# A change to a kernel

A Trainium2 kernel in raw Bass. Each change is traced through the code before it is run; then its result is given, and at the end why.

## The inputs

The reference program's inputs, by name, type and shape:

~~~text
x: float32 [32, 64, 128]
ctx_1024: float32 [32, 1601, 128]
mask_BxS2_bf1: bool [32, 1601]
L0_xattn_self_out_w: float32 [128, 128]
L0_xattn_self_out_b: float32 [128]
L0_xattn_cross_in_w: float32 [384, 128]
L0_xattn_cross_in_b: float32 [384]
L0_xattn_cross_out_w: float32 [128, 128]
L0_xattn_cross_out_b: float32 [128]
L0_xattn_ln1_g: float32 [128]
L0_xattn_ln1_b: float32 [128]
L0_xattn_ln2_g: float32 [128]
L0_xattn_ln2_b: float32 [128]
L0_xattn_ln3_g: float32 [128]
L0_xattn_ln3_b: float32 [128]
L0_xattn_ffn_w1: float32 [512, 128]
L0_xattn_ffn_b1: float32 [512]
L0_xattn_ffn_w2: float32 [128, 512]
L0_xattn_ffn_b2: float32 [128]
L0_attn_Wq: float32 [128, 128]
L0_attn_Wk: float32 [128, 128]
L0_attn_Wv: float32 [128, 128]
L0_attn_Wo: float32 [128, 128]
L0_attn_fmq_w: float32 [16, 16]
L0_attn_fmq_b: float32 [16]
L0_attn_fmk_w: float32 [16, 16]
L0_attn_fmk_b: float32 [16]
L0_attn_rms_w: float32 [16]
L0_ffn_Wr: float32 [128, 8]
L0_ffn_br: float32 [8]
L0_ffn_W1: float32 [8, 128, 192]
L0_ffn_b1: float32 [8, 192]
L0_ffn_W2: float32 [8, 192, 128]
L0_ffn_b2: float32 [8, 128]
L1_xattn_Wq: float32 [1024, 128]
L1_xattn_Wkv: float32 [2048, 128]
L1_xattn_Wout: float32 [128, 1024]
L1_xattn_b_out: float32 [128]
L1_attn_wq: float32 [128, 128]
L1_attn_bq: float32 [128]
L1_attn_wk: float32 [128, 128]
L1_attn_bk: float32 [128]
L1_attn_wv: float32 [128, 128]
L1_attn_bv: float32 [128]
L1_attn_wg: float32 [128, 128]
L1_attn_bg: float32 [128]
L1_attn_wo: float32 [128, 128]
L1_attn_bo: float32 [128]
L1_attn_wd: float32 [16, 128]
L1_attn_bd: float32 [16]
L1_attn_gamma: float32 [128]
L1_attn_beta: float32 [128]
L1_ffn_Wr: float32 [128, 8]
L1_ffn_br: float32 [8]
L1_ffn_W1: float32 [8, 128, 512]
L1_ffn_b1: float32 [8, 512]
L1_ffn_W2: float32 [8, 128, 512]
L1_ffn_b2: float32 [8, 512]
L1_ffn_W3: float32 [8, 512, 128]
L1_ffn_b3: float32 [8, 128]
~~~

## The kernel

This version passes the check below. Parts that the changes do not touch are left out, as marked.

~~~python
from contextlib import ExitStack
import numpy as np
import concourse.bass as bass
from concourse import mybir
P = 128
B, L, D = 32, 64, 128
S = 1601
PAIRS = B // 2
G = 4
GROUPS = PAIRS // G
H = 16
HD = D // H
HP = H // 2
LH = 8
LD = D // LH
XD = 64
HR = 32
HV = HD + 1
# ... lines 19 to 53 left out
R_ITEMS = [("self_out_b", D), ("ln3_g", D), ("ln3_b", D), ("rms", D), ("x_b", D), ("a_bv", D), ("a_bg", D),
           ("a_bd", H), ("a_bo", D), ("a_g", D), ("a_b", D), ("br1", E), ("br2", E)]
R_AT, R_N = layout(R_ITEMS)
# ... lines 57 to 113 left out
def build(nc, A, out, stages=STAGES):
    ctx = ExitStack()
    with ctx:
        c = Shared()
        c.nc, c.A, c.out = nc, A, out
        c.sem = lambda name: ctx.enter_context(nc.semaphore(name))
        sb = lambda name, shape, dt=F32: ctx.enter_context(nc.sbuf_tensor(name, shape, dt))
        c.ps = ctx.enter_context(nc.psum_tensor("banks", [P, 8, 512], F32))
        c.w = sb("weights", [P, W_N])
        c.r = sb("rows", [P, R_N])
        c.c = sb("consts", [P, C_N])
        c.x = sb("x", [P, PAIRS, D])
        c.y = sb("y", [P, PAIRS, D])
        c.xT = sb("xT", [P, PAIRS + 1, D])
# ... lines 128 to 140 left out
            return c.w[:, s + a:s + (n if b is None else b)]
        def R(name):
            s, n = R_AT[name]
            return c.r[:, s:s + n]
        def C(name, a=0, b=None):
# ... lines 146 to 152 stand in the diff
        left = stages + 1
        for n, segment in enumerate(segments):
            segment = segment[:left]
            left -= len(segment)
            sems = []
# ... lines 158 to 160 left out
            c.sem = new_sem
# ... lines 162 to 166 left out
def run_segment(c, parts, last):
    nc = c.nc
    before = []
    for m in parts:
        m.before, before = before, m.after
    with nc.Block() as block:
# ... lines 173 to 181 left out
        def _(sp):
            run("sp", sp)
            if last:
                for s, v in before:
                    sp.wait_ge(s, v)
# ... lines 187 to 189 left out
        def _(pe):
            run("pe", pe)
        @block.vector
        def _(dve):
            run("dve", dve)
        @block.scalar
        def _(act):
            run("act", act)
        @block.gpsimd
        def _(pool):
            run("pool", pool)
class Carver:
    def __init__(self, c):
        self.c, self.at = c, 0
    def f32(self, *shape):
        n = int(np.prod(shape))
        v = self.c.arena[:, self.at:self.at + n]
        self.at += n
        assert self.at <= self.c.ARENA, self.at
        if len(shape) > 1:
            names = "abcdef"[:len(shape)]
            v = v.rearrange(f"p ({' '.join(names)}) -> p {' '.join(names)}", **dict(zip(names[1:], shape[1:])))
        return v
    def bf16(self, *shape):
# ... lines 214 to 217 left out
        if len(shape) > 1:
            names = "abcdef"[:len(shape)]
            v = v.rearrange(f"p ({' '.join(names)}) -> p {' '.join(names)}", **dict(zip(names[1:], shape[1:])))
# ... lines 221 to 223 left out
def spread(ap, n, axis=2):
    if axis == 2:
        return ap.unsqueeze(2).to_broadcast([P, ap.shape[1], n])
    return ap.unsqueeze(1).to_broadcast([P, n, ap.shape[1]])
def setup(c):
    A = c.A
# ... lines 230 to 239 stand in the diff
        eng.memset(c.dec[:], -5.0 * LN2).then_inc(constant, 1)
# ... lines 241 to 252 stand in the diff
class Norm:
    def __init__(self, c, k, name, affine=None):
        self.c, self.affine = c, affine
        self.stats = k.f32(G, 6)
        self.mv = k.f32(G, 2)
        self.rstd = k.f32(G, 1)
        self.s_stats, self.s_mv, self.s_rstd = (c.sem(f"{name}_{n}") for n in ("stats", "mean_var", "rstd"))
        self.log = k.f32(G)
        self.s_log = c.sem(f"{name}_log")
        self.ready = c.sem(f"{name}_ready")
        if affine:
            self.s_n, self.s_g = c.sem(f"{name}_normed"), c.sem(f"{name}_scaled")
    def dve(self, eng, g, src, dst, wait=None):
        for j in range(G):
            if wait:
                wait(j)
            eng.bn_stats(self.stats[:, j, :], src(j)).then_inc(self.s_stats, 1)
        for j in range(G):
            eng.wait_ge(self.s_stats, nth(g, j))
            settle(self.c, eng)
            eng.bn_aggr(self.mv[:, j, :], self.stats[:, j, :]).then_inc(self.s_mv, 1)
        last = self.s_n if self.affine else self.ready
        for j in range(G):
            if j == 0:
                eng.wait_ge(self.s_rstd, g + 1)
            eng.tensor_scalar(dst(j), src(j), self.mv[:, j, 0:1], self.rstd[:, j, :], ALU.subtract,
                              ALU.mult).then_inc(last, 1)
        if self.affine:
            for j in range(G):
                eng.wait_ge(self.s_n, nth(g, j))
                eng.tensor_tensor(dst(j), dst(j), self.c.R(self.affine[0]), ALU.mult).then_inc(self.s_g, 1)
# ... lines 284 to 286 left out
    def act(self, eng, g):
        eng.wait_ge(self.s_mv, g * G + G)
        eng.activation(self.log, self.mv[:, :, 1], ACT.Ln, bias=self.c.eps[:, 0:1]).then_inc(self.s_log, 1)
        eng.wait_ge(self.s_log, g + 1)
        eng.activation(self.rstd[:, :, 0], self.log, ACT.Exp, scale=-0.5).then_inc(self.s_rstd, 1)
class Norms:
    def __init__(self, c, k, name):
        self.c = c
        self.stats, self.mv = k.f32(PAIRS, 6), k.f32(PAIRS, 2)
        self.var, self.rstd = k.f32(PAIRS), k.f32(PAIRS)
        self.s_stats, self.s_mv, self.s_var, self.s_rstd, self.ready = (
            c.sem(f"{name}_{n}") for n in ("stats", "mean_var", "var", "rstd", "normed"))
    def dve_stats(self, eng, src):
        for g in range(GROUPS):
            for i in range(g * G, g * G + G):
                eng.bn_stats(self.stats[:, i, :], src(i)).then_inc(self.s_stats, 1)
            for i in range(g * G, g * G + G):
                eng.wait_ge(self.s_stats, i + 1)
                settle(self.c, eng)
                eng.bn_aggr(self.mv[:, i, :], self.stats[:, i, :]).then_inc(self.s_mv, 1)
    def pool(self, eng):
        for g in range(GROUPS):
            r = slice(g * G, g * G + G)
            eng.wait_ge(self.s_mv, g * G + G)
            eng.tensor_tensor(self.var[:, r], self.mv[:, r, 1], self.c.eps[:].to_broadcast([P, G]), ALU.add).then_inc(self.s_var, 1)
            eng.wait_ge(self.s_var, g + 1)
            eng.tensor_tensor(self.rstd[:, r], self.var[:, r], self.c.power[:].to_broadcast([P, G]),
                              ALU.pow).then_inc(self.s_rstd, 1)
    def dve_apply(self, eng, g, src, dst):
        eng.wait_ge(self.s_rstd, g + 1)
        for i in range(g * G, g * G + G):
            eng.tensor_scalar(dst(i), src(i), self.mv[:, i, 0:1], self.rstd[:, i:i + 1], ALU.subtract,
                              ALU.mult).then_inc(self.ready, 1)
class Turn:
    def __init__(self, c, name):
        self.c = c
        self.ps, self.ready = c.sem(f"{name}_psum"), c.sem(f"{name}_ready")
    def pe(self, eng, g, src, bank, made):
        for j in range(G):
            eng.wait_ge(made, nth(g, j))
            eng.transpose(bank(j), src(j), self.c.C("ident")).then_inc(self.ps, 1)
    def act(self, eng, g, bank, dst, **kw):
        for j in range(G):
            eng.wait_ge(self.ps, nth(g, j))
            eng.activation(dst(j), bank(j), ACT.Identity if kw else ACT.Copy, **kw).then_inc(self.ready, 1)
class HeadMix:
# ... lines 333 to 335 left out
        self.pt = k.f32(G, 2 * 512)
# ... lines 337 to 357 left out
    def dve_values(self, eng, g):
        c = self.c
        for j in range(G):
            eng.wait_ge(self.s_vps, nth(g, j))
            half = c.C("half").unsqueeze(1).unsqueeze(3).to_broadcast([P, 2 * HP, 2, HD])
# ... lines 363 to 385 left out
    def act_turn(self, eng, g):
        c = self.c
        for j in range(G):
            eng.wait_ge(self.s_ptps, nth(g, j))
            eng.activation(self.pt[:, j, :].rearrange("p (x n) -> p x n", x=2), c.ps[:, 2 * j:2 * j + 2, :],
                           ACT.Copy).then_inc(self.s_pt, 1)
    def pe_mix(self, eng, g):
        c = self.c
        for j in range(G):
            eng.wait_ge(self.s_pt, nth(g, j))
            for b in range(2):
                for hp in range(HP):
                    mm = eng.matmul(c.ps[b * L:(b + 1) * L, 2 * j, hp * 2 * HD:(hp + 1) * 2 * HD],
                                    self.pt[:, j, hp * P + b * L:hp * P + (b + 1) * L],
# ... lines 400 to 402 left out
def heads(ap, h=H):
    return ap.rearrange("p (h d) -> p h d", h=h)
def self_attention(c):
    m = Stage()
    k = Carver(c)
    N = PAIRS
    scale = D ** -0.5
    xn, on = c.o, c.y
    norms = Norms(c, k, "sa_pre")
    keys = k.f32(N, 2, 4, L)
# ... lines 413 to 429 stand in the diff
            at = slice(y * 4 * L, (y + 1) * 4 * L)
            if y == 0:
# ... lines 432 to 438 stand in the diff
                for x in range(2):
                    h = slice(HR * (2 * y + x), HR * (2 * y + x) + HR)
                    mm = eng.matmul(c.ps[b * L:(b + 1) * L, bank + x, at], c.xT[h, i, b * L:(b + 1) * L],
                                    keys[h, i, b].rearrange("p h q -> p (h q)"), start=True, stop=True)
            mm.then_inc(s["half" if y == 0 else "scores"], 1)
        def turn(i):
# ... lines 445 to 457 stand in the diff
            wait_if(eng, s["heads"], i)
            if i == 0:
                eng.wait_ge(s["values"], 4 * GROUPS)
            for n in range(HP):
                hp = 2 * QUAD[n // 2] + n % 2
                for b in range(2):
                    mm = eng.matmul(c.ps[b * L:(b + 1) * L, 6, hp * 2 * HV:(hp + 1) * 2 * HV],
                                    pt[:, i % 2, n * P + b * L:n * P + (b + 1) * L],
                                    vals[:, i, b, hp].rearrange("p h d -> p (h d)"), start=True, stop=True)
            mm.then_inc(s["mixed"], 1)
        def turn_heads(g):
            eng.wait_ge(s["heads"], 4 * g + 4)
            wait_if(eng, s["yT"], g)
            for j in range(G):
                mm = eng.transpose(c.ps[:, 7, j * P:(j + 1) * P], on[:, g * G + j, :], c.C("ident"))
            mm.then_inc(s["oT_psum"], 1)
        def project(g):
            eng.wait_ge(s["oT"], g + 1)
            eng.matmul(c.ps[:, 7, :], c.C("ident"), grp(xn, g), start=True, stop=False, skip_group_check=True)
            eng.matmul(c.ps[:, 7, :], c.C("ident"), c.R("self_out_b").unsqueeze(1).to_broadcast([P, G, D]), start=False,
                       stop=False, skip_group_check=True)
            for j in range(G):
                mm = eng.matmul(c.ps[:, 7, j * D:(j + 1) * D], oT[:, j * P:(j + 1) * P], c.W("self_out"), start=False,
                                stop=True, skip_group_check=True)
            mm.then_inc(s["proj"], 1)
        def turn_out(g):
            eng.wait_ge(s["normed"], 4 * g + 4)
# ... lines 485 to 528 stand in the diff
            for b in range(2):
                for h2 in range(2):
                    r = slice(h2 * L, (h2 + 1) * L)
                    eng.activation(vals[r, g * G:(g + 1) * G, b, :, h2, 0:HD],
                                   c.ps[r, 6 + b, :].rearrange("p (j n e d) -> p j n e d", j=G, e=2, d=HD)[:, :, :, h2, :],
                                   ACT.Copy).then_inc(s["values"], 1)
        def copy_scores(i):
            bank = 2 * (i % 2)
            view = c.ps[:, bank:bank + 2, :].rearrange("p x (h q) -> p (x h) q", q=L)
            eng.wait_ge(s["sentinels"], 1)
# ... lines 539 to 549 stand in the diff
            eng.wait_ge(s["probs_psum"], i + 1)
# ... lines 551 to 579 stand in the diff
        for h2 in range(2):
            r = slice(h2 * L, (h2 + 1) * L)
# ... lines 582 to 597 stand in the diff
            eng.wait_ge(s["copied"], i + 1)
            for h in range(H):
                last = eng.max(m8[:, i % 2, h, :], sc[:, i % 2, h, :])
            last.then_inc(s["top8"], 1)
        def mark(i):
            eng.wait_ge(s["top8"], i + 1)
            wait_if(eng, s["rest_exps"], i - 1)
            settle(c, eng)
            for h in range(H):
                last = eng.match_replace(rest[:, i % 2, h, :], m8[:, i % 2, h, :], sc[:, i % 2, h, :], GONE)
            last.then_inc(s["marked"], 1)
        def divide(i):
            view = c.ps[:, 6, 0:H * HV].rearrange("p (h e) -> p h e", e=HV)
            eng.wait_ge(s["mixed"], i + 1)
            eng.reciprocal(rden[:, i % 2, :], view[:, :, HD]).then_inc(s["recips"], 1)
            eng.wait_ge(s["recips"], i + 1)
            eng.tensor_tensor(heads(on[:, i, :]), view[:, :, 0:HD], spread(rden[:, i % 2, :], HD), ALU.mult)\
               .then_inc(s["heads"], 1)
        def measure(g):
            eng.wait_ge(s["proj"], g + 1)
            for j in range(G):
                eng.bn_stats(stats[:, j, :], c.ps[:, 7, j * D:(j + 1) * D]).then_inc(s["stats"], 1)
            for j in range(G):
                eng.wait_ge(s["stats"], nth(g, j))
                settle(c, eng)
                eng.bn_aggr(mv[:, j, :], stats[:, j, :]).then_inc(s["mean_var"], 1)
        def norm(g):
            eng.wait_ge(s["rstd"], g + 1)
            for j in range(G):
# ... lines 627 to 643 stand in the diff
    return m
def cross_attention_0(c):
    m = Stage()
    scale = HD ** -0.5
    VW = KT * H * HV + HR
    k = Carver(c)
# ... lines 650 to 662 left out
    sem = lambda n: c.sem(f"x0_{n}")
    two = lambda n: [sem(f"{n}{i}") for i in range(2)]
    ctx_loaded = two("ctx_loaded")
    k_ps, k_copied, k_high, k_split = sem("k_psum"), sem("k_copied"), sem("k_high"), sem("k_split")
    k4_preset = two("k4_preset")
    k4_loaded = [two(f"k4_loaded{i}") for i in range(2)]
    q_ps, q_made, q_high, q_low, q_part, q_spread = (sem(f"q_{n}") for n in ("psum", "made", "high", "low", "part", "spread"))
    v_preset, v_ps, v_made = sem("v_preset"), sem("v_psum"), sem("v_made")
    a_ps, a_max = sem("a_psum"), sem("a_max")
    mx_made, mx_high, mx_low, l_zero, unit_made, l_made, m_ps, q4b_made = (sem(f"m_{n}") for n in (
        "max", "high", "low", "zero", "unit", "spread", "psum", "queries"))
    st_ps, p_made = sem("scores_psum"), sem("probs")
    o_ps, o_masked, s1_made, f_ps, f_rec, f_out = (sem(f"o_{n}") for n in (
# ... lines 676 to 686 left out
    def sp(eng):
# ... lines 688 to 692 left out
        def spread_keys(i, b, sh):
            if sh == 0:
                eng.wait_ge(k_split, i * 8 + 4 * b + 4)
            wait_if(eng, st_ps, i * 28 + 14 * b + 7 * sh - 21)
            eng.wait_ge(k4_preset[b], 1)
            for s in (2 * sh, 2 * sh + 1):
                for t, src in ((0, kh), (1, kl), (2, kh)):
                    for rt in range(2):
                        to, at = L * rt + 2 * HD * t, L * rt + 2 * HD * s
                        eng.dma_start(k4[to:to + 2 * HD, b, s, 0:S], src[at:at + 2 * HD, 0:S])\
                           .then_inc(k4_loaded[b][sh], 16)
# ... lines 704 to 751 left out
    def pe(eng):
# ... lines 753 to 757 left out
        def keys(i, b, n):
# ... lines 759 to 763 left out
        def values(i, b, n):
            take_bank7((v_made, i * 8 + 4 * b + n + 1))
            for kt in range(4 * n, min(4 * n + 4, KT)):
                w = P if kt < KT - 1 else KL
                mm = eng.matmul(c.ps[0:w, 7, (kt % 4) * P:(kt % 4 + 1) * P], ctxT[:, b, kt * P:kt * P + w],
                                c.W("c_wv"), start=True, stop=True)
            mm.then_inc(v_ps, 1)
# ... lines 771 to 810 left out
        def scores(i, v, st):
# ... lines 812 to 816 left out
            bank = 2 + 2 * (at % 2)
# ... lines 818 to 827 left out
        def mix(i, v, st):
# ... lines 829 to 943 left out
        eng.tensor_copy(unit, c.C("ident")).then_inc(unit_made, 1)
# ... lines 945 to 979 left out
    def act(eng):
        def keys(i, b, n):
# ... lines 982 to 985 left out
        def values(i, b, n):
            eng.wait_ge(v_ps, i * 8 + 4 * b + n + 1)
            eng.wait_ge(v_preset, 1)
            kts = min(4, KT - 4 * n)
            w = P if n < 3 else KL
            o = v9[0:w, b, 4 * n * H * HV:(4 * n + kts) * H * HV].rearrange("p (h e) -> p h e", e=HV)[:, :, 0:HD]
            s = c.ps[0:w, 7, 0:kts * P].rearrange("p (h e) -> p h e", e=HD)
            eng.activation(o, s, ACT.Copy).then_inc(v_made, 1)
        def exps(i, v, st):
            at = 7 * v + st
            eng.wait_ge(st_ps, i * 28 + at + 1)
            bank = 2 + 2 * (at % 2)
            w, n = (P, 512) if st < STEPS - 1 else (KL, 256)
            eng.activation(pr[0:w, at % 4, :].rearrange("p (x n) -> p x n", x=2)[:, :, 0:n], c.ps[0:w, bank:bank + 2, 0:n],
                           ACT.Exp, scale=scale).then_inc(p_made, 1)
# ... lines 1001 to 1019 left out
    m.engines = dict(sp=sp, pool=pool, pe=pe, dve=dve, act=act)
    m.after = [(f_out, PAIRS * UNITS)]
    return m
def rows(buf):
    return lambda j: buf[:, j, :]
def feed_forward(c):
# ... lines 1026 to 1028 left out
    oT, yT = k.f32(2, G * P), k.f32(2, G * P)
# ... lines 1030 to 1039 left out
    grp = lambda buf, g: buf[:, g * G:(g + 1) * G, :].rearrange("p i d -> p (i d)")
    PROJ, TURN, HIDDEN, OUT = 0, 2, 4, 6
    pair = lambda bank, j: c.ps[:, bank, j * P:(j + 1) * P]
    def pe(eng):
        def proj(g):
# ... lines 1045 to 1052 left out
        def turn(g):
            eng.wait_ge(s["normed2"], G * g + G)
            wait_if(eng, s["x2T"], g - 1)
            wait_if(eng, s["x2Tb"], g - 1)
            for j in range(G):
                mm = eng.transpose(pair(TURN + g % 2, j), n2[:, g % 2, j, :], c.C("ident"))
            mm.then_inc(s["turned"], 1)
# ... lines 1060 to 1089 left out
    def act(eng):
# ... lines 1091 to 1094 left out
        def turned(g):
# ... lines 1096 to 1179 left out
    m.engines = dict(pe=pe, dve=dve, act=act, pool=pool)
    m.after = [(s["x_ready"], PAIRS)]
    return m
def linear_attention(c):
    m = Stage()
    k = Carver(c)
    N = PAIRS
    xn, on = c.y, c.o
# ... lines 1188 to 1190 left out
    norms = Norms(c, k, "la_pre")
# ... lines 1192 to 1195 left out
    sq, oT = k.f32(G * D), k.f32(GROUPS, G * D)
# ... lines 1197 to 1201 left out
    grp = lambda buf, g: buf[:, g * G:(g + 1) * G, :].rearrange("p i d -> p (i d)")
    by_head = lambda a: a.rearrange("p (h d) -> p h d", d=LD)
    def pe(eng):
# ... lines 1205 to 1239 left out
        def mix(g):
# ... lines 1241 to 1293 left out
        eng.activation(lg, ss, ACT.Ln, scale=1.0 / LD, bias=c.eps[:, 0:1]).then_inc(s["logs"], 1)
        eng.wait_ge(s["logs"], 1)
        eng.activation(rr, lg, ACT.Exp, scale=-0.5).then_inc(s["rstd"], 1)
# ... lines 1297 to 1299 left out
    def pool(eng):
        norms.pool(eng)
    def dve(eng):
# ... lines 1303 to 1308 left out
        def values(g):
            eng.wait_ge(s["v_psum"], g + 1)
            eng.tensor_copy(grp(v, g), c.ps[:, 7, :]).then_inc(s["v_made"], 1)
# ... lines 1312 to 1320 left out
            eng.tensor_copy(grp(on, g), c.ps[:, 4, :]).then_inc(s["heads"], 1)
# ... lines 1322 to 1343 left out
    m.engines = dict(pe=pe, dve=dve, act=act, pool=pool)
    m.after = [(s["x_ready"], GROUPS)]
    return m
def mixture(c, layer):
# ... lines 1348 to 1350 left out
    N = PAIRS
# ... lines 1352 to 1360 left out
    xn = k.f32(N, D)
    stats, mv, var, rstd = k.f32(N, 6), k.f32(N, 2), k.f32(N), k.f32(N)
# ... lines 1363 to 1373 left out
    A = c.A
    last_use = {u: e for e in range(E) for u, _ in need(e)}
    xT = lambda g: c.xT[:, g * G:(g + 1) * G, :].rearrange("p i d -> p (i d)")
    def sp(eng):
# ... lines 1378 to 1457 left out
    def pool(eng):
        eng.wait_ge(s["mean_var"], N)
        eng.tensor_tensor(var, mv[:, :, 1], c.eps[:].to_broadcast([P, N]), ALU.add).then_inc(s["var"], 1)
        eng.wait_ge(s["var"], 1)
        eng.tensor_tensor(rstd, var, c.power[:].to_broadcast([P, N]), ALU.pow).then_inc(s["rstd"], 1)
    def dve(eng):
# ... lines 1464 to 1479 left out
            eng.tensor_copy(pr[:, :, 0:E], lg).then_inc(s["probs"], 1)
# ... lines 1481 to 1489 left out
            eng.tensor_tensor(pr[:, :, 0:E], ex, spread(sm, E), ALU.mult).then_inc(s["probs"], 1)
# ... lines 1491 to 1532 left out
        for g in range(GROUPS):
            for e in range(E):
                if layer == 2:
                    for f in range(FT):
# ... lines 1537 to 1541 left out
                        eng.scalar_tensor_tensor(out=hT[:, n % NH, :], in0=c.ps[:, 2 * (n % 2) + 1, :],
                                                 scalar=c.W("m2_b2", n % units, n % units + 1), in1=gate[:, n % 2, :],
                                                 op0=ALU.add, op1=ALU.mult).then_inc(s["hidden"], 1)
# ... lines 1545 to 1548 left out
    m.engines = dict(sp=sp, pe=pe, dve=dve, act=act, pool=pool)
    m.after = [(s["out_added"], GROUPS * E), (s["bias_added"], GROUPS)]
    return m
def mixture_0(c):
    return mixture(c, 1)
def queries_1(c):
# ... lines 1555 to 1566 stand in the diff
                eng.wait_ge(s["folded"], 4)
            for q in range(4):
                for h2 in range(2):
                    r = slice(h2 * XD, (h2 + 1) * XD)
                    for x in range(2):
                        hp = 2 * q + x
                        mm = eng.matmul(c.ps[:, 2 * q + h2, x * D:(x + 1) * D], w[r, 2 * a, hp * D:(hp + 1) * D],
                                        w[r, 2 * a + 1, hp * D:(hp + 1) * D], start=True, stop=True)
# ... lines 1575 to 1581 stand in the diff
                eng.wait_ge(s["fold_psum"], 4 * a + q + 1)
                eng.activation(dst[:, 4 * q:4 * q + 4, :].rearrange("p (x h) d -> p h x d", h=2),
# ... lines 1584 to 1596 stand in the diff
    scale = XD ** -0.5
    HU = H // 2
    QU = HU * L
    TU = HU // 2
    UNITS = 2 * B
    TILES = UNITS * KT
# ... lines 1603 to 1625 left out
    rows = st[:, 0, 0:4, :].rearrange("p t q -> p (t q)")
    sem = lambda n: c.sem(f"x1_{n}")
    two = lambda n: [sem(f"{n}{i}") for i in range(2)]
    ctxT_loaded, mask_loaded, ctx_loaded = sem("ctxT_loaded"), sem("mask_loaded"), two("ctx_loaded")
    preset, unit_made, mask_turned, hidden = sem("preset"), sem("unit_made"), sem("mask_turned"), sem("mask_ready")
    ctx_high, ctx_split = sem("ctx_high"), sem("ctx_split")
    q_ps, q_high, q_low = sem("q_psum"), sem("q_high"), sem("q_low")
    scored, copied, peaks = sem("scores_psum"), sem("scores_copied"), sem("running_max")
    p_ps, mx_made, mx_high, mx_low, m_ps = (sem(f"max_{n}") for n in ("turned", "made", "high", "low", "spread"))
    shifted, exps, sums = sem("shifted"), sem("probs"), sem("probs_summed")
    mixed, u_made = sem("mixed"), sem("mix_copied")
    d_ps, recips, y_ps, y_added = sem("den_psum"), sem("recips"), sem("y_psum"), sem("y_added")
    bias_ready, f_ps, out_made = sem("bias_ready"), sem("out_psum"), sem("out_made")
    R_MAX, R_SHIFT, R_MIX, R_SMALL = 3, 4, 5, 7
# ... lines 1640 to 1646 left out
    def sp(eng):
# ... lines 1648 to 1695 left out
    def pe(eng):
# ... lines 1697 to 1701 left out
        def scores(n):
            v, kt = n // KT, n % KT
            bt, b, half = v // 2, v // 2 % 2, v % 2
# ... lines 1705 to 1729 left out
        def mix(n):
            v, kt = n // KT, n % KT
            b = v // 2 % 2
            if kt == 0:
                eng.wait_ge(ctx_loaded[b], (v // 4 + 1) * 32)
                wait_if(eng, u_made, v - 1)
            eng.wait_ge(exps, v * NP + kt // 2 + 1)
            eng.matmul(c.ps[:, R_MIX + v % 2, :], ctxn[:, b, kt * D:(kt + 1) * D], st[:, v % 2, kt, :],
                       start=kt == 0, stop=kt == KT - 1).then_inc(mixed, 1)
# ... lines 1739 to 1753 left out
        def queries(i, x):
            take_small((q_low, i * 4 + x + 1))
            for h in range(4):
                mm = eng.matmul(c.ps[:, R_SMALL, h * P:(h + 1) * P], c.fold[:, 4 * x + h, :], c.xT[:, i, :], start=True, stop=True)
            mm.then_inc(q_ps, 1)
        def final(bt):
            b = bt % 2
# ... lines 1761 to 1766 stand in the diff
            mm = eng.transpose(c.ps[0:w, R_SMALL, kt * B:(kt + 1) * B], rows[0:B, kt * P:kt * P + w], c.C("ident")[0:B, 0:B])
        mm.then_inc(mask_turned, 1)
# ... lines 1769 to 1780 stand in the diff
                denominators(v - 1)
            if kt == 3 and v > 0:
                project(v - 1)
            if kt == 5 and v + 1 < UNITS:
                turn_peaks(v + 1)
            if kt == 8 and v + 1 < UNITS:
                spread_shift(v + 1)
            if (v % 4, kt) in QUERIES and v // 4 + 1 < PAIRS:
# ... lines 1789 to 1802 left out
    def dve(eng):
        def running_max(n):
# ... lines 1805 to 1807 left out
            eng.wait_ge(copied, n + 1)
# ... lines 1809 to 1864 left out
        eng.tensor_copy(unit, c.C("ident")).then_inc(unit_made, 1)
# ... lines 1866 to 1894 left out
    def act(eng):
        def copy(n):
            v, kt = n // KT, n % KT
            eng.wait_ge(scored, n + 1)
            wait_if(eng, mixed, n - 2 * KT + 1)
            if v >= 2:
                eng.wait_ge(sums, (v - 2) * NP + max(kt // 2, 1))
            eng.activation(st[:, v % 2, kt, :], c.ps[:, n % SB, :], ACT.Identity, bias=hide[:, kt, v // 2:v // 2 + 1])\
               .then_inc(copied, 1)
# ... lines 1904 to 1936 left out
    m.engines = dict(sp=sp, pool=pool, pe=pe, dve=dve, act=act)
    m.after = [(out_made, B)]
    return m
def rotary_attention(c):
    m = Stage()
    k = Carver(c)
    N = PAIRS
    xn, qT, gate, on = c.fold, c.foldv, c.y, c.o
    wqr, wkr, br = k.f32(D), k.f32(D), k.f32(2)
    norms = Norms(c, k, "ra_pre")
    kT, ta, tb = k.f32(2, G * D), k.f32(2, G * D), k.f32(2, G * D)
    keys = k.f32(N, 2, 4, L)
# ... lines 1949 to 1951 left out
    dd, sc, pt = k.f32(2, H * L), k.f32(2, H * L), k.f32(2, 2 * 512)
    mx, rden = k.f32(2, H), k.f32(2, H)
    rs, vr, rstd = k.f32(2, G * H), k.f32(G * H), k.f32(G * H)
    sq, oT = k.f32(G * D), k.f32(G * D)
# ... lines 1956 to 1961 left out
    grp = lambda buf, g: buf[:, g * G:(g + 1) * G, :].rearrange("p i d -> p (i d)")
    by_head = lambda a: a.rearrange("p (h d) -> p h d", d=HD)
    four = lambda row: row.unsqueeze(1).to_broadcast([P, G, D])
    LAST = N + 11
    GW = D + H
    QUAD = (0, 2, 1, 3)
    at, _ = R_AT["a_bg"]
    gate_bias = c.r[:, at:at + GW].unsqueeze(1).to_broadcast([P, 2, GW])
    gate_ps = c.ps[:, 6:8, 0:2 * GW].rearrange("p x (j n) -> p x j n", j=2)
    def pe(eng):
# ... lines 1972 to 1989 left out
        def values(g):
            wait_if(eng, s["values"], 4 * g)
            for j in range(G):
                for b in range(2):
                    at = (j % 2) * 2 * D + b * D
                    for h2 in range(2):
                        mm = eng.matmul(c.ps[h2 * L:(h2 + 1) * L, 6 + j // 2, at:at + D],
                                        c.xT[:, g * G + j, b * L:(b + 1) * L], c.W("a_wv"), start=True, stop=True)
            mm.then_inc(s["values_psum"], 1)
# ... lines 1999 to 2020 left out
        def scores(i, y):
            bank = 2 * (i % 2)
# ... lines 2023 to 2036 left out
            for b in range(2):
                for x in range(2):
                    h = slice(HR * (2 * y + x), HR * (2 * y + x) + HR)
                    mm = eng.matmul(c.ps[b * L:(b + 1) * L, bank + x, at], qT[h, i, b * L:(b + 1) * L],
                                    keys[h, i, b].rearrange("p h q -> p (h q)"), start=False, stop=True,
                                    skip_group_check=True)
            mm.then_inc(s["half" if y == 0 else "scores"], 1)
        def turn(i):
            eng.wait_ge(s["exps"], i + 1)
            eng.wait_ge(s["probs"], i)
            if i == 0:
                eng.wait_ge(s["decay_e"], 1)
            for hp in range(HP):
                mm = eng.transpose(c.ps[:, 4 + hp // 4, (hp % 4) * P:(hp % 4 + 1) * P], sc[:, i % 2, hp * P:(hp + 1) * P],
                                   c.C("ident"))
            mm.then_inc(s["probs_psum"], 1)
        def mix(i):
# ... lines 2054 to 2082 left out
        def project(g):
# ... lines 2084 to 2087 left out
            for j in range(G):
                mm = eng.matmul(c.ps[:, 7, j * D:(j + 1) * D], oT[:, j * P:(j + 1) * P], c.W("a_wo"), start=False, stop=True,
                                skip_group_check=True)
# ... lines 2091 to 2111 left out
    def act(eng):
# ... lines 2113 to 2116 left out
        def spread_keys(g):
            eng.wait_ge(s["rotated"], g + 1)
            for h in range(4):
                eng.activation(keys[:, g * G:(g + 1) * G, :, h, :].rearrange("p i b q -> p (i b) q"),
                               kT[:, g % 2, :].rearrange("p (x q) -> p x q", q=L), ACT.Copy,
                               scale=c.C("head4")[:, h:h + 1]).then_inc(s["keys"], 1)
        def evict_values(g):
            eng.wait_ge(s["preset"], 3)
            eng.wait_ge(s["values_psum"], g + 1)
            for x in range(2):
                at = g * G + 2 * x
                for h2 in range(2):
                    r = slice(h2 * L, (h2 + 1) * L)
                    eng.activation(vals[r, at:at + 2, :, :, h2, 0:HD].rearrange("p i b h d -> p (i b h) d"),
                                   c.ps[r, 6 + x, :].rearrange("p (n e d) -> p n e d", e=2, d=HD)[:, :, h2, :],
                                   ACT.Copy).then_inc(s["values"], 1)
# ... lines 2133 to 2145 left out
        eng.activation(flat, flat, ACT.Identity, bias=c.one[:, 0:1]).then_inc(s["decay_e1"], 1)
# ... lines 2147 to 2149 left out
        eng.activation(flat, flat, ACT.Exp, scale=-8.0 * LN2, bias=c.dec[:, 0:1]).then_inc(s["decay_x"], 1)
        eng.wait_ge(s["decay_x"], 1)
        eng.activation(flat, flat, ACT.Ln, scale=-1.0, bias=c.one[:, 0:1]).then_inc(s["decay"], 1)
# ... lines 2153 to 2155 left out
        def exps(i):
            eng.wait_ge(s["shifted"], i + 1)
            eng.activation(sc[:, i % 2, :], sc[:, i % 2, :], ACT.Exp).then_inc(s["exps"], 1)
        def copy(i):
            eng.wait_ge(s["probs_psum"], i + 1)
            wait_if(eng, s["mixed"], i - 1)
            eng.activation(pt[:, i % 2, :].rearrange("p (x n) -> p x n", x=2), c.ps[:, 4:6, :], ACT.Copy)\
               .then_inc(s["probs"], 1)
# ... lines 2164 to 2195 left out
    def dve(eng):
# ... lines 2197 to 2219 left out
        def shift(i):
            bank = 2 * (i % 2)
            view = c.ps[:, bank:bank + 2, :].rearrange("p x (h q) -> p (x h) q", q=L)
# ... lines 2223 to 2227 left out
        def divide(i):
            view = c.ps[:, 6, 0:H * HV].rearrange("p (h e) -> p h e", e=HV)
            eng.wait_ge(s["mixed"], i + 1)
            eng.reciprocal(rden[:, i % 2, :], view[:, :, HD]).then_inc(s["recips"], 1)
            eng.wait_ge(s["recips"], i + 1)
            eng.tensor_tensor(heads(on[:, i, :]), view[:, :, 0:HD], spread(rden[:, i % 2, :], HD), ALU.mult)\
               .then_inc(s["heads"], 1)
# ... lines 2235 to 2250 left out
        def scale(g):
# ... lines 2252 to 2279 left out
    m.engines = dict(pe=pe, dve=dve, act=act, pool=pool)
    m.after = [(s["x_ready"], GROUPS)]
# ... lines 2282 to 2285 left out
def kernel(**inputs):
# ... lines 2287 to 2345 left out
    ctx = v["ctx_1024"]
    a = dict(
# ... lines 2348 to 2350 left out
        rows=_np.broadcast_to(_np.concatenate([row(v[r[n]], width) for n, width in R_ITEMS])[None], (P, R_N)),
        consts=constants(),
# ... lines 2353 to 2369 left out
~~~

## The check

Each version is built for the chip and then run in the instruction-level simulator with its race detector on. The run must end, and the outputs must be finite and agree with the reference within bounds. A version can fail by a data race, a semaphore race, a deadlock, NaN or inf, wrong values, a read of memory that it has not written, or a refusal by the build. The simulator fills memory that was never written with NaN and refuses most reads of bytes that still belong to an earlier tile.

## Change 1, to the kernel above

~~~diff
--- before.py
+++ after.py
@@ -146,7 +146,9 @@
             s, n = C_AT[name]
             return c.c[:, s + a:s + (n if b is None else b)]
         c.W, c.R, c.C = W, R, C
-        c.loaded = ctx.enter_context(nc.semaphore("inputs_loaded"))
+        c.x_loaded = ctx.enter_context(nc.semaphore("x_loaded"))
+        c.c_loaded = ctx.enter_context(nc.semaphore("consts_loaded"))
+        c.loaded = ctx.enter_context(nc.semaphore("weights_loaded"))
         c.stored = ctx.enter_context(nc.semaphore("output_stored"))
         segments = [[setup, self_attention, cross_attention_0, feed_forward, linear_attention],
                     [mixture_0, queries_1], [cross_attention_1], [rotary_attention, mixture_1]]
@@ -230,10 +232,10 @@
     m = Stage()
     constant = c.sem("constants_set")
     def sp(eng):
+        eng.dma_start(c.x[:], A["x"].rearrange("(i b) l d -> (b l) i d", b=2)).then_inc(c.x_loaded, 16)
+        eng.dma_start(c.c[:], A["consts"]).then_inc(c.c_loaded, 16)
+        eng.dma_start(c.r[:], A["rows"]).then_inc(c.loaded, 16)
         eng.dma_start(c.w[:], A["weights"]).then_inc(c.loaded, 16)
-        eng.dma_start(c.r[:], A["rows"]).then_inc(c.loaded, 16)
-        eng.dma_start(c.c[:], A["consts"]).then_inc(c.loaded, 16)
-        eng.dma_start(c.x[:], A["x"].rearrange("(i b) l d -> (b l) i d", b=2)).then_inc(c.loaded, 16)
     def pool(eng):
         eng.memset(c.xT[:, PAIRS, :], 0.0).then_inc(constant, 1)
         eng.memset(c.one[:], 1.0).then_inc(constant, 1)
@@ -241,12 +243,16 @@
         eng.memset(c.eps[:], EPS).then_inc(constant, 1)
         eng.memset(c.power[:], -0.5).then_inc(constant, 1)
     m.engines = dict(sp=sp, pool=pool)
-    m.after = [(c.loaded, 64), (constant, 5)]
+    m.after = [(constant, 5)]
     return m
 def settle(c, dve):
     n = c.spared % 64
     dve.memset(c.spare[:, n:n + 1], 0.0)
     c.spared += 1
+def stir(c, eng, bank, n):
+    busy = c.C("twice").bitcast(BF16)
+    for _ in range(n):
+        eng.matmul(c.ps[:, bank, :], busy[:, 0:P], busy, start=True, stop=True, skip_group_check=True)
 def wait_if(eng, sem, value):
     if value > 0:
         eng.wait_ge(sem, value)
@@ -413,17 +419,17 @@
     vals = k.f32(N, 2, HP, 2, HV)
     sc, rest = k.f32(2, H, L + PAD), k.f32(2, H, L + PAD)
     m8 = k.f32(2, H, 8)
-    all_e, rest_e, pt = k.f32(2, H * L), k.f32(2, H * L), k.f32(2, 2 * 512)
+    all_e, rest_e, pt = k.f32(4, H * L), k.f32(2, H * L), k.f32(2, 2 * 512)
     rden = k.f32(2, H)
     oT = k.f32(G * D)
     stats, mv, var, rstd = k.f32(G, 6), k.f32(G, 2), k.f32(G), k.f32(G)
     s = {n: c.sem(f"sa_{n}") for n in (
-        "preset", "sentinels", "turned", "xT", "keys", "values_psum", "values", "half", "scores", "copied", "all_exps",
-        "top8", "marked", "rest_exps", "probs_psum", "probs", "mixed", "recips", "heads", "oT_psum", "oT", "proj", "stats",
+        "preset", "sentinels", "turned", "xT", "keys", "first_keys", "values_psum", "values", "half", "scores", "copied", "all_exps",
+        "top8", "marked", "rest_exps", "chosen", "probs_psum", "probs", "mixed", "recips", "heads", "oT_psum", "oT", "proj", "stats",
         "mean_var", "var", "rstd", "normed", "yT_psum", "yT")}
     grp = lambda buf, g: buf[:, g * G:(g + 1) * G, :].rearrange("p i d -> p (i d)")
     QUAD = (0, 2, 1, 3)
-    LAST = N + 6
+    LAST = N + 7
     def pe(eng):
         def scores(i, y):
             bank = 2 * (i % 2)
@@ -432,7 +438,10 @@
                 wait_if(eng, s["copied"], i - 1)
                 wait_if(eng, s["all_exps"], i - 1)
                 eng.wait_ge(s["xT"], i // G + 1)
-                eng.wait_ge(s["keys"], 4 * (i // G) + 4)
+                if i < G:
+                    eng.wait_ge(s["first_keys"], 4)
+                else:
+                    eng.wait_ge(s["keys"], 4 * (i // G))
             else:
                 eng.wait_ge(s["half"], i + 1)
             for b in range(2):
@@ -445,13 +454,10 @@
             wait_if(eng, s["probs"], i)
             if i == 0:
                 eng.wait_ge(s["xT"], GROUPS)
-            eng.wait_ge(s["all_exps"], i + 1)
-            eng.wait_ge(s["rest_exps"], i + 1)
+            eng.wait_ge(s["chosen"], i + 1)
             for n in range(HP):
                 o = c.ps[:, 4 + n // 4, (n % 4) * P:(n % 4 + 1) * P]
-                r = slice(n * P, (n + 1) * P)
-                eng.matmul(o, all_e[:, i % 2, r], c.C("ident"), start=True, stop=False)
-                mm = eng.matmul(o, rest_e[:, i % 2, r], c.C("minus"), start=False, stop=True)
+                mm = eng.transpose(o, all_e[:, i % 4, n * P:(n + 1) * P], c.C("ident"))
             mm.then_inc(s["probs_psum"], 1)
         def mix(i):
             eng.wait_ge(s["probs"], i + 1)
@@ -485,44 +491,59 @@
             for j in range(G):
                 mm = eng.transpose(c.ps[:, 7, j * P:(j + 1) * P], on[:, g * G + j, :], c.C("ident"))
             mm.then_inc(s["yT_psum"], 1)
-        for g in range(GROUPS):
-            bank = 4 + g % 2
+        def turn_in(g):
             wait_if(eng, s["xT"], g - 1)
             for j in range(G):
                 i = g * G + j
                 eng.wait_ge(norms.ready, i + 1)
-                mm = eng.transpose(c.ps[:, bank, j * P:(j + 1) * P], xn[:, i, :], c.C("ident"))
+                mm = eng.transpose(c.ps[:, 4 + g % 2, j * P:(j + 1) * P], xn[:, i, :], c.C("ident"))
             mm.then_inc(s["turned"], 1)
+        def values(g):
             wait_if(eng, s["values"], 4 * g)
             for b in range(2):
                 mm = eng.matmul(c.ps[:, 6 + b, :], c.C("twice", b * P, (b + 1) * P), grp(xn, g), start=True, stop=True)
             mm.then_inc(s["values_psum"], 1)
-            if g == 0:
-                scores(0, 0)
-                scores(0, 1)
-        for t in range(LAST):
+        eng.wait_ge(c.c_loaded, 16)
+        turn_in(0)
+        turn_in(1)
+        scores(0, 0)
+        values(0)
+        scores(0, 1)
+        scores(1, 0)
+        turn_in(2)
+        scores(1, 1)
+        values(1)
+        turn_in(3)
+        values(2)
+        eng.wait_ge(c.loaded, 32)
+        for t in range(1, LAST):
             if t + 1 < N:
                 scores(t + 1, 0)
-            if 1 <= t <= N:
-                mix(t - 1)
+            if 3 <= t < N + 3:
+                mix(t - 3)
             if t + 1 < N:
                 scores(t + 1, 1)
-            if t < N:
-                turn(t)
+            if 2 <= t < N + 2:
+                turn(t - 2)
+            if t == 1:
+                values(3)
             for g in range(GROUPS):
-                if t == 4 * g + 5:
+                if t == 4 * g + 7:
                     turn_heads(g)
-                if t == 4 * g + 6:
+                if t == 4 * g + 8:
                     project(g)
-                if t == 4 * g + 8:
+                if t == 4 * g + 10:
                     turn_out(g)
     def act(eng):
-        def spread_keys(g):
-            eng.wait_ge(s["xT"], g + 1)
+        def first_keys():
+            eng.wait_ge(s["xT"], 1)
             for h in range(4):
-                eng.activation(keys[:, g * G:(g + 1) * G, :, h, :].rearrange("p i b q -> p (i b) q"),
-                               grp(c.xT, g).rearrange("p (x q) -> p x q", q=L), ACT.Copy,
-                               scale=c.C("head4")[:, h:h + 1]).then_inc(s["keys"], 1)
+                eng.activation(keys[:, 0:G, :, h, :].rearrange("p i b q -> p (i b) q"),
+                               grp(c.xT, 0).rearrange("p (x q) -> p x q", q=L), ACT.Copy,
+                               scale=c.C("head4")[:, h:h + 1]).then_inc(s["first_keys"], 1)
+        def copy_turned(g):
+            eng.wait_ge(s["turned"], g + 1)
+            eng.activation(grp(c.xT, g), c.ps[:, 4 + g % 2, :], ACT.Copy).then_inc(s["xT"], 1)
         def evict_values(g):
             eng.wait_ge(s["preset"], 3)
             eng.wait_ge(s["values_psum"], g + 1)
@@ -539,11 +560,11 @@
             eng.wait_ge(s["scores"], i + 1)
             wait_if(eng, s["marked"], i - 1)
             eng.activation(sc[:, i % 2, :, 0:L], view, ACT.Copy).then_inc(s["copied"], 1)
-            wait_if(eng, s["probs_psum"], i - 1)
-            eng.activation(heads(all_e[:, i % 2, :]), view, ACT.Exp, scale=scale).then_inc(s["all_exps"], 1)
+            wait_if(eng, s["probs_psum"], i - 3)
+            eng.activation(heads(all_e[:, i % 4, :]), view, ACT.Exp, scale=scale).then_inc(s["all_exps"], 1)
         def exps(i):
             eng.wait_ge(s["marked"], i + 1)
-            wait_if(eng, s["probs_psum"], i - 1)
+            wait_if(eng, s["chosen"], i - 1)
             eng.activation(heads(rest_e[:, i % 2, :]), rest[:, i % 2, :, 0:L], ACT.Exp, scale=scale)\
                .then_inc(s["rest_exps"], 1)
         def copy(i):
@@ -551,29 +572,35 @@
             wait_if(eng, s["mixed"], i - 1)
             eng.activation(pt[:, i % 2, :].rearrange("p (x n) -> p x n", x=2), c.ps[:, 4:6, :], ACT.Copy)\
                .then_inc(s["probs"], 1)
-        for g in range(GROUPS):
-            eng.wait_ge(s["turned"], g + 1)
-            eng.activation(grp(c.xT, g), c.ps[:, 4 + g % 2, :], ACT.Copy).then_inc(s["xT"], 1)
-            spread_keys(g)
-            if g == 0:
-                copy_scores(0)
-            evict_values(g)
-        for t in range(LAST + 1):
-            if 1 <= t <= N:
-                copy(t - 1)
+        eng.wait_ge(c.c_loaded, 16)
+        copy_turned(0)
+        first_keys()
+        copy_turned(1)
+        copy_scores(0)
+        evict_values(0)
+        copy_scores(1)
+        copy_turned(2)
+        evict_values(1)
+        copy_turned(3)
+        eng.wait_ge(c.loaded, 32)
+        for t in range(1, LAST + 1):
+            if t <= N:
+                exps(t - 1)
+            if t <= 2:
+                evict_values(t + 1)
             if t + 1 < N:
                 copy_scores(t + 1)
             for g in range(GROUPS):
-                if t == 4 * g + 6:
+                if t == 4 * g + 8:
                     eng.wait_ge(s["oT_psum"], g + 1)
                     wait_if(eng, s["proj"], g)
                     eng.activation(oT, c.ps[:, 7, :], ACT.Copy).then_inc(s["oT"], 1)
-                if t == 4 * g + 9:
+                if t == 4 * g + 11:
                     eng.wait_ge(s["yT_psum"], g + 1)
                     eng.activation(grp(c.xT, g), c.ps[:, 7, :], ACT.Identity, scale=c.W("ln1_gc"), bias=c.W("ln1_bc"))\
                        .then_inc(s["yT"], 1)
-            if t < N:
-                exps(t)
+            if 2 <= t < N + 2:
+                copy(t - 2)
     def pool(eng):
         eng.memset(vals.rearrange("p i b h e d -> p (i b h e d)"), 0.0).then_inc(s["preset"], 1)
         eng.wait_ge(s["preset"], 1)
@@ -582,16 +609,38 @@
             eng.memset(vals[r, :, :, :, h2, HD:HV].rearrange("p i b h d -> p (i b h) d"), 1.0).then_inc(s["preset"], 1)
         eng.wait_ge(s["preset"], 3)
         norms.pool(eng)
-        for g in range(GROUPS):
+        eng.wait_ge(c.c_loaded, 16)
+        eng.wait_ge(c.loaded, 32)
+        for g in range(1, GROUPS):
+            eng.wait_ge(s["xT"], g + 1)
+            for h in range(4):
+                eng.tensor_tensor(keys[:, g * G:(g + 1) * G, :, h, :].rearrange("p i b q -> p (i b) q"),
+                                  grp(c.xT, g).rearrange("p (x q) -> p x q", q=L),
+                                  c.C("head4")[:, h:h + 1].unsqueeze(2).to_broadcast([P, 2 * G, L]), ALU.mult)\
+                   .then_inc(s["keys"], 1)
+        def choose(i):
+            eng.wait_ge(s["all_exps"], i + 1)
+            eng.wait_ge(s["rest_exps"], i + 1)
+            eng.tensor_tensor(all_e[:, i % 4, :], all_e[:, i % 4, :], rest_e[:, i % 2, :], ALU.subtract).then_inc(s["chosen"], 1)
+        def deviation(g):
             eng.wait_ge(s["mean_var"], 4 * g + 4)
             wait_if(eng, s["normed"], 4 * g)
             eng.tensor_tensor(var, mv[:, :, 1], c.eps[:].to_broadcast([P, G]), ALU.add).then_inc(s["var"], 1)
             eng.wait_ge(s["var"], g + 1)
             eng.tensor_tensor(rstd, var, c.power[:].to_broadcast([P, G]), ALU.pow).then_inc(s["rstd"], 1)
+        for t in range(1, LAST):
+            if t <= N:
+                choose(t - 1)
+            for g in range(GROUPS):
+                if t == 4 * g + 9:
+                    deviation(g)
     def dve(eng):
+        eng.wait_ge(c.x_loaded, 16)
         norms.dve_stats(eng, lambda i: c.x[:, i, :])
         for g in range(GROUPS):
             norms.dve_apply(eng, g, lambda i: c.x[:, i, :], lambda i: xn[:, i, :])
+        eng.wait_ge(c.c_loaded, 16)
+        eng.wait_ge(c.loaded, 32)
         eng.memset(sc[:].rearrange("p g h n -> p (g h) n")[:, :, L:L + PAD], BIG).then_inc(s["sentinels"], 1)
         def top(i):
             eng.wait_ge(s["sentinels"], 1)
@@ -627,17 +676,17 @@
                 eng.tensor_scalar(on[:, g * G + j, :], c.ps[:, 7, j * D:(j + 1) * D], mv[:, j, 0:1], rstd[:, j:j + 1],
                                   ALU.subtract, ALU.mult).then_inc(s["normed"], 1)
         for t in range(LAST):
+            if 4 <= t < N + 4:
+                divide(t - 4)
             if t < N:
                 top(t)
-            if 2 <= t < N + 2:
-                divide(t - 2)
             for g in range(GROUPS):
-                if t == 4 * g + 8:
+                if t == 4 * g + 10:
                     norm(g)
             if t < N:
                 mark(t)
             for g in range(GROUPS):
-                if t == 4 * g + 7:
+                if t == 4 * g + 9:
                     measure(g)
     m.engines = dict(pe=pe, dve=dve, act=act, pool=pool)
     m.after = [(s["yT"], GROUPS)]
@@ -1555,12 +1604,13 @@
     m = Stage()
     k = Carver(c)
     w = k.f32(4, HP * D)
-    xn = k.f32(G, D)
-    pre, turn = Norm(c, k, "q1_pre"), Turn(c, "q1_xT")
-    s = {n: c.sem(f"q1_{n}") for n in ("w_loaded", "fold_psum", "folded")}
+    xn = c.y
+    norms = Norms(c, k, "q1_pre")
+    s = {n: c.sem(f"q1_{n}") for n in ("w_loaded", "fold_psum", "folded", "turned", "xT")}
     def sp(eng):
         eng.dma_start(w.rearrange("p a n -> p (a n)"), c.A["xw"]).then_inc(s["w_loaded"], 16)
     def pe(eng):
+        stir(c, eng, 0, 24)
         eng.wait_ge(s["w_loaded"], 16)
         for a in range(2):
             if a == 1:
@@ -1575,7 +1625,11 @@
                 mm.then_inc(s["fold_psum"], 1)
         eng.wait_ge(s["folded"], 8)
         for g in range(GROUPS):
-            turn.pe(eng, g, rows(xn), lambda j: c.ps[:, 2 * j, 0:P], pre.ready)
+            for j in range(G):
+                i = g * G + j
+                eng.wait_ge(norms.ready, i + 1)
+                mm = eng.transpose(c.ps[:, g, j * P:(j + 1) * P], xn[:, i, :], c.C("ident"))
+            mm.then_inc(s["turned"], 1)
     def act(eng):
         for a, dst in ((0, c.fold), (1, c.foldv)):
             for q in range(4):
@@ -1584,13 +1638,17 @@
                                c.ps[:, 2 * q:2 * q + 2, 0:2 * D].rearrange("p h (x d) -> p h x d", x=2),
                                ACT.Copy).then_inc(s["folded"], 1)
         for g in range(GROUPS):
-            pre.act(eng, g)
-            turn.act(eng, g, lambda j: c.ps[:, 2 * j, 0:P], lambda j: c.xT[:, g * G + j, :])
+            eng.wait_ge(s["turned"], g + 1)
+            eng.activation(c.xT[:, g * G:(g + 1) * G, :].rearrange("p i d -> p (i d)"), c.ps[:, g, :], ACT.Copy)\
+               .then_inc(s["xT"], 1)
+    def pool(eng):
+        norms.pool(eng)
     def dve(eng):
-        for g in range(GROUPS):
-            pre.dve(eng, g, lambda j: c.x[:, g * G + j, :], rows(xn), wait=lambda j: wait_if(eng, turn.ready, g * G))
-    m.engines = dict(sp=sp, pe=pe, dve=dve, act=act)
-    m.after = [(turn.ready, PAIRS), (s["folded"], 8)]
+        norms.dve_stats(eng, lambda i: c.x[:, i, :])
+        for g in range(GROUPS):
+            norms.dve_apply(eng, g, lambda i: c.x[:, i, :], lambda i: xn[:, i, :])
+    m.engines = dict(sp=sp, pe=pe, dve=dve, act=act, pool=pool)
+    m.after = [(s["xT"], GROUPS), (s["folded"], 8)]
     return m
 def cross_attention_1(c):
     m = Stage()
@@ -1761,6 +1819,7 @@
             take_small((out_made, bt + 1))
             mm = eng.matmul(c.ps[b * L:(b + 1) * L, R_SMALL, 0:D], c.C("stack"), acc[:, b, :], start=True, stop=True)
             mm.then_inc(f_ps, 1)
+        stir(c, eng, R_MIX + 1, 14)
         eng.wait_ge(hidden, 3)
         for kt in range(KT):
             w = P if kt < KT - 1 else KL
@@ -1769,12 +1828,15 @@
         held["until"] = (hidden, 5)
         for x in range(4):
             queries(0, x)
+            stir(c, eng, R_MIX + 1, 5)
         eng.wait_ge(unit_made, 1)
         for n in range(LEAD):
             scores(n)
             if n == KT + 1:
+                stir(c, eng, R_MIX + 1, 8)
                 turn_peaks(0)
         spread_shift(0)
+        stir(c, eng, R_MIX + 1, 10)
         def between(n):
             v, kt = n // KT, n % KT
             if kt == 1 and v > 0:
~~~

### Trace

1. Hunks in order.
- build: new semaphores `x_loaded` and `c_loaded`; `loaded` stays.
- setup: x goes on `x_loaded`, consts on `c_loaded`, rows and weights on `loaded`. `m.after` keeps only `(constant, 5)`.
- `stir`: bf16 matmuls of `C("twice")` into one whole bank.
- self_attention buffers: `all_e` has 4 slots; new `first_keys` and `chosen`; `LAST = 23`.
- PE: new key waits; `turn` transposes `all_e[i % 4]` into banks 4 and 5; new prologue; shifted loop.
- ACT: `first_keys`, `copy_turned`, new waits, shifted loop.
- Pool: keys of groups 1 to 3, `choose`, `deviation`.
- DVE: load waits, shifted loop.
- queries_1: `xn = c.y`, `Norms`, banks 0 to 3, a Pool part, `stir` on bank 0.
- cross_attention_1: four `stir` calls on bank `R_MIX + 1 = 6`.

2. The removed `(c.loaded, 64)`. Does any engine read an input early?
- DVE waits `c.x_loaded, 16` before `dve_stats`.
- PE (`ident`, `twice`) and ACT (`head4`) start with `c.c_loaded, 16`. Pool waits it before the key products; of what setup fills, `norms.pool` reads only `eps` and `power`, which `constant` covers.
- `self_out`, `self_out_b`, `ln1_gc` and `ln1_bc` are read after `wait_ge(c.loaded, 32)`.
- Two DMAs share `loaded`. The Trainium skill, "DMA: Bandwidth & Descriptors", warns that a partial count on a shared semaphore proves nothing. 32 is the full count of both, so the wait is sound.
- Later stages start behind `yT`, which ACT raises after both its load waits.

3. Prologue, looking for a cycle.
- PE order: `turn_in(0)`, `turn_in(1)`, then `scores(0,0)` needs `xT` 1 and `first_keys` 4, the first two ACT items.
- `copy_scores(0)` needs `sentinels`. DVE sets it after all `dve_apply`, which needs only `norms.pool`, placed before the Pool load waits.
- `turn_in(2)` rewrites bank 4 after `xT` 1; `turn_in(3)` rewrites bank 5 after `xT` 2.
- `values(1)` waits `values` 4, `values(2)` waits 8, `values(3)` at t=1 waits 12. These come from `evict_values` 0, 1 (prologue) and 2 (ACT t=1, after `exps(0)`, which needs only `mark(0)`).
- Each `values(g)` follows `turn_in(g)`, whose `norms.ready` waits cover `xn`.
No wait points forward in a circle.

4. Keys. Pool raises `keys` four times per group for g = 1 to 3, so totals are 4, 8, 12. `scores(4,0)` waits 4 and `scores(12,0)` waits 12, which matches. ACT and Pool write disjoint groups. All Pool operands are SBUF with shape [128, 8, 64]. ACT overwrites `c.xT` group g at t=4g+11 behind `yT_psum`. PE raises that after scores that waited for these keys, so the Pool reads are finished.

5. `all_e` and `rest_e`.
- `copy_scores(4)` writes slot 0 and waits `probs_psum` 1, from `turn(0)`, which waited `chosen` 1. Both the Pool write and the PE read of the slot are covered.
- `copy_scores(15)` writes slot 3 and waits 12, from `turn(11)`.
- `exps(2)` writes `rest_e` slot 0 and waits `chosen` 1, from `choose(0)`. `exps(15)` waits 14, from `choose(13)`.
- `choose(i)` waits `all_exps` and `rest_exps` at i+1.
- Value: the old pair gave allᵀ·ident + restᵀ·minus. The transpose of `all_e - rest_e` is the same quantity, and fp32 goes to PSUM uncast.

6. Steady loop.
- PE t=2: `turn(0)` waits `xT` 4 and `chosen` 1. Pool reaches `choose(0)` after the key loop, which needs `xT` 4 from the ACT prologue.
- PE t=3: `mix(0)` waits `probs` 1 and `values` 16, both from ACT t=2. This also frees banks 6 and 7 for `divide` and `turn_heads(0)`.
- `mix(i)` at PE t=i+3 waits `heads` i, from `divide(i-1)`, first in DVE t=i+3. That needs `mix(i-1)` and `mark(i+2)`, whose `copied` i+3 and `rest_exps` i+1 come from ACT t=i+1.
- `copy(t-2)` needs `turn(t-2)`, which waits `probs` t-2 from ACT t-1. `copy(i)` still waits `mixed` i-1 for `pt`.
- `m8` slot reuse: `top(i)` waits `copied` i+1, and that copy waited `marked` i-1.
Every producer sits at an earlier or equal step.

7. Bank 7 chain, g=1.
- `turn_heads` at PE t=11 waits `heads` 8 (`divide(7)`, DVE t=11) and `yT` 1. ACT gives `yT` at t=11 after `copy_scores(12)`, whose scores precede `turn_heads` in PE t=11.
- `oT` copy at ACT t=12, `project` at PE t=12, `measure` at DVE t=13.
- `deviation` at Pool t=13 follows `choose(12)`. Does it starve ACT? `exps(14)` needs `chosen` 13, given before `deviation`. `choose(13)` comes after it and is first needed by `turn(13)` at PE t=15, while `project(1)` ran at t=12.
- `norm` at DVE t=14, `turn_out` at PE t=14.
- Last group: `measure` and `deviation` at 21, `norm` and `turn_out` at 22 < 23, `yT` at 23 inside `range(1, LAST + 1)`. `divide(15)` at 19, `mix(15)` at 18, `copy(15)` at 17. All counts are reached.

8. `stir` operands. `twice` is read as `b * P:(b + 1) * P` for b = 0, 1, so it holds 256 floats, that is 512 bf16 columns: one bank of fp32 output. The contents of `constants()` are left out. The product is never read, since every later user of these banks begins with `start=True` or a transpose.

9. `stir` in queries_1, bank 0. The next PE write to bank 0 is the fold matmul on rows 0:64; rows 64:128 go to bank 1. The Trainium skill, "PSUM — Partial Sum Buffer", states that matmuls start and complete in program order, and it names different row tiles of one tiling mode as the colliding case. The stir uses all 128 rows, which overlap rows 0:64, so that case does not arise. The `run` lines that apply `m.before` are left out.

10. Rest of queries_1. DVE writes `c.y[:, i]` and PE reads it after `norms.ready` i+1. PE waits `folded` 8 before writing banks 0 to 3. ACT reads bank g after `turned` g+1 while PE writes bank g+1. `m.after` waits `xT` 4, which is reached. `(var + eps) ** -0.5` equals the old exp(-0.5·ln) form. `c.y` is scratch in linear_attention (`xn, on = c.y, c.o`); the mixture lines that might touch it are left out.

11. `stir` in cross_attention_1, bank 6. The other named banks are 3, 4, 5 and 7. `mix` writes `R_MIX + v % 2`, so bank 6 is first used at v=1 with `start=kt == 0`. All four stirs precede the main loop on PE. No printed line reads bank 6 before that mix.

12. Space. `all_e` grows by 2048 floats, 8 KiB, and four semaphores are added. `ARENA` and the semaphore pool are left out, so neither total can be formed.

13. Weighing. No printed line gives a race, a cycle or a changed value. The riskiest new access is ACT's rewrite of `all_e[:, i % 4, :]` over Pool's in-place subtraction and PE's transpose. It is closed by `wait_if(eng, s["probs_psum"], i - 3)` together with `eng.wait_ge(s["chosen"], i + 1)`. The remaining doubt lies in unseen arena and semaphore limits. The version should pass.

Verdict before the run: it passes the check (chance of passing: 82 in 100).

### Result

The version passed the check. It also gave the right result on a Trainium2 chip.

## Why change 1 passed

A near version failed with a data race:

~~~text
PsumBankConflict: PSUM bank conflict (core 0): Activation READ(banks) and the earlier PE WRITE(banks) both use PSUM bank 0, partitions 0-31, and nothing orders them: the earlier instruction is PE instruction #10715 and engine Activation is only synchronized with PE instructions through #10712.
Prior Instruction I-22276 :  PE Matmult wait:S[q1_pre_normed]>=4 out=[dt.float32@banks_set+384:[[4096, 128], [1, 128]]] in=[dt.float32@consts_set:[[1908, 128], [1, 128]], dt.float32@y_set+384:[[2048, 128], [1, 128]]] start_tensor_calc=True stop_tensor_calc=True is_transpose=True tile_size=(128, 128) tile_position=(0, 0)  update:S[q1_xT_psum]++1
[cut]
~~~

From that version to this one (the hunks that bear on the fault; 11 others are left out):

~~~diff
--- before.py
+++ after.py
@@ -1619,5 +1626,9 @@
         eng.wait_ge(s["folded"], 8)
         for g in range(GROUPS):
-            turn.pe(eng, g, lambda j: xn[:, g * G + j, :], lambda j: c.ps[:, g, j * P:(j + 1) * P], norms.ready)
+            for j in range(G):
+                i = g * G + j
+                eng.wait_ge(norms.ready, i + 1)
+                mm = eng.transpose(c.ps[:, g, j * P:(j + 1) * P], xn[:, i, :], c.C("ident"))
+            mm.then_inc(s["turned"], 1)
     def act(eng):
         for a, dst in ((0, c.fold), (1, c.foldv)):
@@ -1628,5 +1639,7 @@
                                ACT.Copy).then_inc(s["folded"], 1)
         for g in range(GROUPS):
-            turn.act(eng, g, lambda j: c.ps[:, g, j * P:(j + 1) * P], lambda j: c.xT[:, g * G + j, :])
+            eng.wait_ge(s["turned"], g + 1)
+            eng.activation(c.xT[:, g * G:(g + 1) * G, :].rearrange("p i d -> p (i d)"), c.ps[:, g, :], ACT.Copy)\
+               .then_inc(s["xT"], 1)
     def pool(eng):
         norms.pool(eng)
~~~

The tightest place is the packing of four transposes into one PSUM bank in `queries_1`. The old code gave each pair its own bank, `c.ps[:, 2 * j, 0:P]`, so the per-pair wait in `Turn.act` was enough. The change writes `c.ps[:, g, j * P:(j + 1) * P]`, four pairs in bank g.

The near version kept `Turn` with that layout. `Turn.act` waits `nth(g, j)` and reads pair j while PE still writes later pairs of the same bank. The message names bank 0, partitions 0-31, and the PE transpose with `S[q1_pre_normed]>=4` and `banks_set+384`, which is j = 3 of g = 0. ACT was synchronized only through #10712, three before #10715, so the read is likely the copy of j = 0.

The rule comes from the Trainium skill, "PSUM — Partial Sum Buffer": two engines on one bank and quadrant collide even at different columns, and matmuls complete in program order. The message agrees.

In this version `mm.then_inc(s["turned"], 1)` sits on the last of the four transposes, and ACT runs `eng.wait_ge(s["turned"], g + 1)` before one copy of `c.ps[:, g, :]`. PE's later transposes go to banks g+1 up to 3, and `eng.wait_ge(s["folded"], 8)` puts them all after the fold copies.

The trace in hindsight. Step 10 decided it: "ACT reads bank g after `turned` g+1 while PE writes bank g+1" is the ordering that the near version lacked. Step 13 ranked the `all_e` rewrite as the riskiest access; the near run points at the bank packing in `queries_1`.



Steps 8 to 12 rested partly on left-out lines: `constants()` and the width of `twice`, `run` with `m.before`, the mixture's use of `c.y`, the readers of bank 6, and `ARENA`. The pass settles these doubts, along with the room for 8 KiB more `all_e` and for the added semaphores.

To carry over. When a change packs several TensorE outputs into one PSUM bank that each had a bank before, check that the reader's wait covers the last write to that bank. A per-slice wait kept from the old layout lets the read overlap later writes to other columns of the bank.
